# A change to a kernel

A Trainium2 kernel in raw Bass. Each change is traced through the code before it is run; then its result is given, and at the end why.

## The inputs

The reference program's inputs, by name, type and shape:

~~~text
x: float32 [64, 256, 256]
adj: int32 [256, 256]
L0_gnn_mlp1_w: float32 [256, 512]
L0_gnn_mlp1_b: float32 [512]
L0_gnn_mlp2_w: float32 [512, 256]
L0_gnn_mlp2_b: float32 [256]
L0_gnn_W_fc: float32 [512, 512]
L0_gnn_a_fc: float32 [1024, 1]
L0_gnn_W_hand: float32 [256, 256]
L0_gnn_a_hand: float32 [512, 1]
L0_ffn_attention_mask: float32 [8, 1, 1, 4096]
L0_ffn_wr: float32 [256, 1]
L0_ffn_br: float32 [1]
L0_ffn_w1: float32 [256, 1024]
L0_ffn_b1: float32 [1024]
L0_ffn_w2: float32 [1024, 256]
L0_ffn_b2: float32 [256]
L1_gnn_W: float32 [256, 256]
L1_gnn_a: float32 [512, 1]
L1_ffn_W_in: float32 [256, 1160]
L1_ffn_conv_w: float32 [640, 4]
L1_ffn_conv_b: float32 [640]
L1_ffn_dt_bias: float32 [8]
L1_ffn_A_log: float32 [8]
L1_ffn_D: float32 [8]
L1_ffn_norm_w: float32 [512]
L1_ffn_W_out: float32 [512, 256]
L1_ffn_W_lin: float32 [256, 256]
L1_ffn_b_lin: float32 [256]
~~~

## The kernel

This version passes the check below. Parts that the changes do not touch are left out, as marked.

~~~python
from contextlib import ExitStack
import numpy as np
import concourse.bass as bass
from concourse import mybir
ALU = mybir.AluOpType
ACT = mybir.ActivationFunctionType
F32 = mybir.dt.float32
I32 = mybir.dt.int32
AX_X = mybir.AxisListType.X
P = 128
EPS = 1e-5
ALPHA = 0.2
# ... lines 13 to 15 left out
STEPS = {
    "tensor": [
        ("b_res", 1), ("b_bcast", 1), ("q_ffn2", 2), ("b_pturn", 1), ("q_scatter", 2), ("b_att", 1),
        ("m_xbc_a", 3), ("a_turn", 0), ("m_xbc_b", 3), ("m_da", 3), ("g_turn", 2), ("a_mlp1.0", 0),
        ("g_proj", 2), ("a_mlp1.1", 0), ("g_bcast", 2), ("m_cum_col", 3), ("a_fc.0", 0), ("a_fc.1", 0),
        ("a_bcast", 0), ("m_cb", 3), ("g_pturn", 2), ("q_route", 1), ("m_xrow", 3), ("g_att", 2),
        ("a_att.0", 0), ("a_att.1", 0), ("q_gather", 1), ("q_ffn1.0", 1), ("m_y.0", 3), ("m_y.1", 3),
        ("a_uturn", 0), ("q_ffn1.1", 1), ("m_yturn", 3), ("a_mlp2", 0), ("m_out", 3), ("m_turn", 2),
        ("b_proj", 0), ("m_z", 2),
    ],
    "scalar": [
        ("b_proj", 1), ("m_z", 3), ("m_dt_exp", 3), ("b_exp", 1), ("b_pturn", 1), ("b_att", 1), ("b_elu_b", 1),
        ("a_turn", 0), ("m_xbc_a", 3), ("m_xbc_b", 3), ("g_turn", 2), ("g_proj", 2), ("a_mlp1", 0),
        ("m_silu", 3), ("g_exp", 2), ("g_pturn", 2), ("a_factors", 0), ("q_route", 1), ("a_fcol", 0),
        ("m_xrow", 3), ("m_decay.0", 3), ("g_att", 2), ("a_att", 0), ("q_gather", 1), ("m_decay.1", 3),
        ("a_elu_b", 0), ("m_yturn", 3), ("q_gelu_a", 1), ("m_gated", 3), ("a_mlp2", 0), ("m_turn", 2),
        ("q_gelu_c", 1),
    ],
    "vector": [
        ("q_ffn2", 2), ("b_proj", 1), ("a_stats", 0), ("b_mask", 1), ("b_lrelu", 1), ("b_max", 1),
        ("q_scatter", 2), ("m_gate", 3), ("b_pturn", 1), ("q_x2", 2), ("g_stats", 2), ("a_norm", 0),
# ... lines 37 to 50 stand in the diff
        ("a_load", 0), ("m_spread", 3), ("a_residual", 0), ("m_store", 3),
    ],
}
def log1p_coefficients(degree):
    nodes = (1 + np.cos(np.pi * (np.arange(64) + 0.5) / 64)) / 18
    root = np.sqrt(nodes)
    return [float(c) for c in np.polynomial.polynomial.polyfit(nodes, np.arctanh(root) / root, degree)]
def gnn_ffn_mamba_kernel(nc, x, adj, mlp1_w, mlp1_b, mlp2_w, mlp2_b, W_fc, a_fc, W_hand, a_hand,
                         wr, br, w1, b1, w2, b2, gW, ga, W_in, conv_w, conv_b, dt_bias, A_log, D_skip,
                         norm_w, W_out, W_lin, b_lin, out):
    B, N, D = x.shape
    H = mlp1_w.shape[1]
    F = w1.shape[1]
    DI = W_out.shape[0]
    NH = D_skip.shape[0]
    HD = DI // NH
    DS = (conv_w.shape[0] - DI) // 2
    TAPS = conv_w.shape[1]
    U = N // P
    KD = D // P
    KH = H // P
    KF = F // P
    KI = DI // P
    KX = KI + 1
    TOPK = max(1, int(0.5 * N)) - 1
    PAD = TAPS - 1
# ... lines 77 to 80 left out
    with ExitStack() as ctx:
        def sb(name, shape, dt=F32):
            return ctx.enter_context(nc.sbuf_tensor(name, shape, dt))
# ... lines 84 to 100 left out
        w_in = sb("w_in", [P, KD, W_in.shape[1]])
        w_conv = sb("w_conv", [P, KX, TAPS])
        c_conv = sb("c_conv", [P, KX])
# ... lines 104 to 112 left out
        earlier = sb("earlier", [P, U, N])
# ... lines 114 to 172 left out
        rank = sb("rank", [P, U])
        pick = sb("pick", [P, U, P])
        pickT = sb("pickT", [P, N])
        selT = sb("selT", [P, KD, P])
        ga_ = sb("ga_", [P, KF, P])
        gsq = sb("gsq", [P, KF, P])
# ... lines 179 to 185 stand in the diff
        bT = sb("bT", [DS, N])
        cT = sb("cT", [DS, N])
        dt_raw = sb("dt_raw", [P, U * NH])
        dt_a = sb("dt_a", [P, U * NH])
        dt_e = sb("dt_e", [P, U * NH])
        dt_p = sb("dt_p", [P, U * NH])
# ... lines 192 to 196 left out
        cumcol = sb("cumcol", [P, U, NH])
        cumB = sb("cumB", [P, NH, N])
        dec0 = sb("dec0", [P, NH, N])
        dec1 = sb("dec1", [P, NH, P])
# ... lines 201 to 215 left out
        M0, M1, M2 = bank("M0"), bank("M1"), bank("M2")
        def two(b):
            return b[:, :].rearrange("p (u n) -> p u n", u=2)
        def rows1(half, u, extra=0):
            return (A0, A1)[u][:, 0:D + extra] if half == 0 else A2[:, u * D:(u + 1) * D]
        NAMES = """a_stats a_rstd a_xn a_xT_ps a_xT  q_stats q_rstd q_xn
            g_stats g_rstd g_xn g_xT_ps g_xT  m_stats m_rstd m_xn m_xT_ps m_xT
            o1_ps o1_ready h1_ps h1_a h1_b f1_ready fb_ps top_ready gcol_ready
            arg_ready args_ready fac_ready bd_ready low_ready p1_ready y1_ps r1_ready e1_ready e1m_ready
            e1x_ready u1_ready u1T_ps z1_ready o2_ps o2_ready x1_ready
            b_h_ps b_hp b_fc b_fb_ps b_sc b_lr b_nmax b_pr b_pT_ps b_pT b_rr b_y_ps b_ea b_eb b_ec b_ue
            res_ps v1_ready
            g_h_ps g_hp g_fc g_fb_ps g_sc g_lr g_nmax g_pr g_pT_ps g_pT g_rr g_y_ps g_ea g_eb g_ue
# ... lines 229 to 237 stand in the diff
        x0_loaded = sem("x0_loaded")
        cum_stored = sem("cum_stored")
        cum_spread = sem("cum_spread")
        out_stored = sem("out_stored")
# ... lines 242 to 248 stand in the diff
        a_gat_b = yg
        w_out_s = dec0[:, 0:KI, 0:D]
        w_outT = dec0[:, KI:KI + KD + 2, 0:D]
        w_lin_s = ygT[:, 0:KD, 0:D]
        a_log_s = dt_a[:, 0:NH]
        with nc.Block() as setup:
# ... lines 255 to 259 left out
            loads.append((adj_i.bitcast(I32), adj.rearrange("(u p) n -> p u n", p=P)))
# ... lines 261 to 274 left out
            loads.append((w_conv[:], conv_w.rearrange("(k p) t -> p k t", p=P)))
# ... lines 276 to 285 left out
            loads.append((c_conv[:], col(conv_b, KX)))
# ... lines 287 to 295 left out
            def _(sp):
                with nc.allow_non_contiguous_dma("parameters, once"):
                    for dst, src in loads:
                        sp.dma_start(dst, src).then_inc(LD, 16)
# ... lines 300 to 326 left out
            def _(v):
# ... lines 328 to 335 left out
                done(nc.vector.tensor_scalar(adj_f, adj_i.bitcast(I32), 0, None, ALU.is_gt))
                settle()
                done(nc.vector.tensor_scalar(mask0[:], adj_f, -1.0, NEG, ALU.add, ALU.mult))
                settle()
                done(nc.vector.tensor_reduce(rs["g"][:], adj_f, AX_X, ALU.add))
# ... lines 341 to 345 left out
                for u in range(U):
                    done(nc.vector.tensor_scalar(mask1[:, u, :], mask0[:, u, :], nmax["g"][:, u:u + 1], None, ALU.add))
# ... lines 348 to 365 left out
                for m in range(KD):
                    v.wait_ge(PEs, m + 1)
                    done(nc.vector.tensor_copy(w_outT[:, 2 * m:2 * m + 2, :].rearrange("p a n -> p (a n)"),
                                               (A0, A1)[m][:, :]))
                v.wait_ge(PEs, KD + 1)
                for t in range(KI):
# ... lines 372 to 378 stand in the diff
                act.wait_ge(LD, 16 * len(loads))
                nc.scalar.activation(dt_e[:, 0:NH], a_log_s, ACT.Exp).then_inc(AC, 1)
            @setup.tensor
            def _(pe):
                pe.wait_ge(LD, 16 * len(loads))
                pe.wait_ge(PL, 3)
# ... lines 385 to 391 left out
                for t in range(KI):
                    for m in range(KD):
                        last = nc.tensor.matmul((M0, M1)[t // 2][:, (t % 2) * D:(t % 2 + 1) * D],
# ... lines 395 to 397 left out
        def turns(eng, name, steps):
# ... lines 399 to 401 left out
            def turn(t):
                for step, lag in order:
                    b = t - lag
                    if not (isinstance(b, int) and not 1 <= b <= B):
# ... lines 406 to 412 left out
        def parts(name, step, count):
            return {f"{name}.{i}": lambda b, i=i: step(b, i) for i in range(count)}
        def nth(b, per, i):
            return b * per - (per - i)
        def before(eng, semaphore, b):
            if not (isinstance(b, int) and b < 2):
                eng.wait_ge(semaphore, b - 1)
        block = ctx.enter_context(nc.Block())
        @block.sync
        def _(sp):
            def a_load(b):
                before(sp, S["a_xn"], b)
                sp.dma_start(x_in[:], x[b - 1].rearrange("(u p) d -> p u d", p=P)).then_inc(x_loaded, 16)
            def a_residual(b):
                before(sp, S["x1_ready"], b)
                sp.dma_start(x0[:], x[b - 1].rearrange("(u p) d -> p u d", p=P)).then_inc(x0_loaded, 16)
            def m_spread(b):
# ... lines 430 to 432 left out
                sp.dma_start(cumB[:], cum_dram.partition_broadcast(P)).then_inc(cum_spread, 16)
# ... lines 434 to 440 left out
        def _(pool):
# ... lines 442 to 444 left out
            def gate(semaphore, b, part=0):
                after(semaphore, b)
                c = GATES.setdefault((semaphore.name, part), len(GATES))
                nc.gpsimd.tensor_tensor(gate_cols[:, c:c + 1], ones[:, 0:1], ones[:, 0:1], ALU.add)
            def rstd_of(k):
                def step(b):
                    after(S[f"{k}_stats"], nth(b, 2, 2))
                    nc.gpsimd.tensor_tensor(var[k][:], mv[k][:, :, 1], epsilon[:], ALU.add).then_inc(S[f"{k}_rstd"], 1)
                    after(S[f"{k}_rstd"], nth(b, 2, 1))
                    nc.gpsimd.tensor_tensor(rstd[k][:], var[k][:], power[:], ALU.pow).then_inc(S[f"{k}_rstd"], 1)
                return step
            def a_elu_a(b):
                gate(S["e1_ready"], b)
                nc.gpsimd.tensor_scalar(e1m[:], e1[:], 1.0, None, ALU.min).then_inc(S["e1m_ready"], 1)
            def clip(k):
                def step(b):
                    gate(S[f"{k}_ea"], b)
                    nc.gpsimd.tensor_scalar(eb[k][:], ea[k][:], 1.0, None, ALU.min).then_inc(S[f"{k}_eb"], 1)
                return step
            def q_turn(b):
                if not (isinstance(b, int) and b < 2):
                    gate(S["x2_ready"], b - 1)
                after(S["q_xn"], b)
                nc.gpsimd.tensor_tensor(xs[:], x1[:], xn["q"][:], ALU.add).then_inc(S["xs_ready"], 1)
            def q_gelu_b(b):
                gate(S["gsq_ready"], b)
                nc.gpsimd.tensor_scalar(gpl[:], gsq[:], GELU_CUBE, 1.0, ALU.mult, ALU.add).then_inc(S["gpl_ready"], 1)
            def m_turn(b):
                if not (isinstance(b, int) and b < 2):
                    gate(out_stored, 16 * (b - 1))
                after(S["m_xn"], b)
                nc.gpsimd.tensor_tensor(x3b[:], x3[:], c_lin[:, None, :].to_broadcast([P, U, D]),
                                        ALU.add).then_inc(S["x3b_ready"], 1)
            def m_dt(b):
                after(S["dt_copied"], b)
                nc.gpsimd.tensor_tensor(dt_a[:], dt_raw[:], c_dt[:, :, :].rearrange("p u h -> p (u h)"),
                                        ALU.add).then_inc(S["dt_a_ready"], 1)
            CHAIN = 13
            def m_dt_log(b):
                gate(S["dt_e_ready"], b)
                w = dt_w
                links = [
                    lambda: nc.gpsimd.tensor_tensor(w[0][:], dt_e[:], twos[:], ALU.add),
# ... lines 488 to 491 left out
                    lambda: nc.gpsimd.tensor_tensor(w[5][:], w[4][:], log_c[:, 3, :], ALU.add),
                    lambda: nc.gpsimd.tensor_tensor(w[6][:], w[5][:], w[3][:], ALU.mult),
                    lambda: nc.gpsimd.tensor_tensor(w[7][:], w[6][:], log_c[:, 2, :], ALU.add),
                    lambda: nc.gpsimd.tensor_tensor(w[8][:], w[7][:], w[3][:], ALU.mult),
                    lambda: nc.gpsimd.tensor_tensor(w[9][:], w[8][:], log_c[:, 1, :], ALU.add),
                    lambda: nc.gpsimd.tensor_tensor(w[10][:], w[9][:], w[3][:], ALU.mult),
                    lambda: nc.gpsimd.tensor_tensor(w[11][:], w[10][:], log_c[:, 0, :], ALU.add),
# ... lines 499 to 501 left out
                for i, link in enumerate(links):
                    if i:
                        pool.wait_ge(S["dt_chain"], nth(b, CHAIN, i))
                    link().then_inc(S["dt_chain"], 1)
                after(S["dt_chain"], b * CHAIN)
                nc.gpsimd.tensor_tensor(dt[:, :, :].rearrange("p u h -> p (u h)"), w[12][:], dt_p[:],
                                        ALU.add).then_inc(S["dt_ready"], 1)
            def m_da(b):
# ... lines 510 to 523 stand in the diff
                nc.gpsimd.tensor_tensor(xdt[:, :, :].rearrange("p u (h d) -> p (u h) d", h=NH), heads,
                                        dt8[:, :, :].rearrange("p u h -> p (u h)")[:, :, None]
                                        .to_broadcast([P, U * NH, HD]), ALU.mult).then_inc(S["xdt_ready"], 1)
                after(S["xdt_ready"], b)
                for u in range(U):
                    last = nc.gpsimd.tensor_tensor(xr[:, u, :].rearrange("p (h d) -> p h d", h=NH),
                                                   xr[:, u, :].rearrange("p (h d) -> p h d", h=NH),
                                                   d_row[:, :, None].to_broadcast([P, NH, HD]), ALU.mult)
                last.then_inc(S["dx_ready"], 1)
            def m_rms(b):
                gate(S["ss_ready"], b)
                nc.gpsimd.tensor_scalar(ms[:], ss[:], 1.0 / DI, 4.0 * EPS, ALU.mult, ALU.add)\
                    .then_inc(S["rms_ready"], 1)
                after(S["rms_ready"], nth(b, 2, 1))
                nc.gpsimd.tensor_tensor(rms[:], ms[:], power[:], ALU.pow).then_inc(S["rms_ready"], 1)
# ... lines 539 to 545 stand in the diff
            def evac_T(k, src):
                def step(b):
                    act.wait_ge(S[f"{k}_xT_ps"], b)
                    nc.scalar.copy(xT[k][:], two(src)).then_inc(S[f"{k}_xT"], 1)
                return step
            def a_mlp1(b):
                for ps, i, m0 in ((A1, 1, 0), (A2, 2, 2)):
                    act.wait_ge(S["o1_ps"], nth(b, 2, i))
                    for m in (m0, m0 + 1):
                        last = nc.scalar.activation(o1T[:, m, :], ps[:, (m - m0) * N:(m - m0 + 1) * N], ACT.Relu,
                                                    bias=c_mlp1[:, m:m + 1])
                last.then_inc(S["o1_ready"], 1)
            def a_fcol(b):
                act.wait_ge(S["f1_ready"], b)
                for u in range(U):
                    last = nc.scalar.activation(h1[:, u, 0, 0:D], (A0, A1)[u][:, 0:D], ACT.Identity, bias=1.0)
                last.then_inc(S["h1_a"], 1)
            def a_factors(b):
                act.wait_ge(S["gcol_ready"], b)
                nc.scalar.activation(bcol[:], gcol[:], ACT.Exp)
                nc.scalar.activation(dcol[:], gcol[:], ACT.Exp, scale=ALPHA).then_inc(S["bd_ready"], 1)
                act.wait_ge(S["args_ready"], b)
                nc.scalar.activation(fac[:], args[:], ACT.Exp).then_inc(S["fac_ready"], 1)
                act.wait_ge(S["fac_ready"], b)
                act.wait_ge(S["bd_ready"], b)
                for u in range(U):
                    last = nc.scalar.activation(low[:, u, :], fac[:, 1, :], ACT.Copy, scale=dcol[:, u:u + 1])
                last.then_inc(S["low_ready"], 1)
            def a_att(b):
                act.wait_ge(S["r1_ready"], b)
                for half in range(H // D):
                    act.wait_ge(S["y1_ps"], nth(b, 2, half + 1))
                    for u in range(U):
                        last = nc.scalar.activation(e1[:, u, half * D:(half + 1) * D], rows1(half, u), ACT.Exp,
                                                    bias=-1.0, scale=r1[:, u:u + 1])
                last.then_inc(S["e1_ready"], 1)
            def a_elu_b(b):
                act.wait_ge(S["e1m_ready"], b)
                nc.scalar.activation(e1x[:], e1m[:], ACT.Exp, bias=-1.0).then_inc(S["e1x_ready"], 1)
            def a_mlp2(b):
                act.wait_ge(S["o2_ps"], b)
                for m in range(KD):
                    last = nc.scalar.activation(o2T[:, m, :], A1[:, m * N:(m + 1) * N], ACT.Relu,
                                                bias=c_mlp2[:, m:m + 1])
                last.then_inc(S["o2_ready"], 1)
            def proj(k, banks):
                def step(b):
                    act.wait_ge(S[f"{k}_fc"], b)
                    for u in range(U):
                        last = nc.scalar.activation(hp[k][:, u, :], banks[u][:, 0:D], ACT.Identity, bias=1.0)
                    last.then_inc(S[f"{k}_hp"], 1)
                return step
            def softmax(k):
                def step(b):
                    act.wait_ge(S[f"{k}_nmax"], b)
                    for u in range(U):
                        last = nc.scalar.activation(pr[k][:, u, :], lr[k][:, u, :], ACT.Exp,
                                                    bias=nmax[k][:, u:u + 1], accum_out=rs[k][:, u:u + 1])
                    last.then_inc(S[f"{k}_pr"], 1)
                return step
            def pturn(k, ps):
                def step(b):
                    act.wait_ge(S[f"{k}_pT_ps"], b)
                    nc.scalar.copy(pT[k][:], two(ps)).then_inc(S[f"{k}_pT"], 1)
                return step
            def elu_exp(k, ps):
                def step(b):
                    act.wait_ge(S[f"{k}_y_ps"], b)
                    act.wait_ge(S[f"{k}_rr"], b)
                    for u in range(U):
                        last = nc.scalar.activation(ea[k][:, u, :], two(ps)[:, u, :], ACT.Exp, bias=-1.0,
                                                    scale=rr[k][:, u:u + 1])
                    last.then_inc(S[f"{k}_ea"], 1)
                return step
            def b_elu_b(b):
                act.wait_ge(S["b_eb"], b)
                nc.scalar.activation(ec[:], eb["b"][:], ACT.Exp, bias=-1.0).then_inc(S["b_ec"], 1)
            def q_route(b):
                act.wait_ge(S["w_ps"], b)
                nc.scalar.activation(wrow[:], Q0[:, 0:N], ACT.Identity, bias=c_route[:, 0:1])\
                    .then_inc(S["wrow_ready"], 1)
            def q_gather(b):
                act.wait_ge(S["sel_ps"], b)
                nc.scalar.copy(pickT[:], Q0[:, 0:N])
                nc.scalar.copy(selT[:], Q0[:, N:].rearrange("p (k r) -> p k r", k=KD)).then_inc(S["sel_ready"], 1)
            def q_gelu_a(b):
                act.wait_ge(S["ga_ready"], b)
                nc.scalar.activation(gsq[:], ga_[:], ACT.Square).then_inc(S["gsq_ready"], 1)
# ... lines 634 to 647 stand in the diff
                act.wait_ge(S["dt_abs"], b)
                nc.scalar.activation(dt_p[:], dt_a[:], ACT.Relu)
                nc.scalar.activation(dt_e[:], dt_w[13][:], ACT.Exp, scale=-1.0).then_inc(S["dt_e_ready"], 1)
            def m_silu(b):
                act.wait_ge(S["conv"], nth(b, 3, 3))
                before(act, S["ss_ready"], b)
                nc.scalar.activation(th[:], acc[:], ACT.Tanh, scale=0.5).then_inc(S["th_ready"], 1)
            def m_z(b):
                for u in range(U):
                    act.wait_ge(S["z_ps"], nth(b, 3, u + 1))
                    last = nc.scalar.copy(dt_raw[:, u * NH:(u + 1) * NH], (M1, M0)[u][:, D:D + NH])
                    if u == U - 1:
                        last.then_inc(S["dt_copied"], 1)
                    nc.scalar.activation(tz[:, u, 0:D], (M1, M0)[u][:, 0:D], ACT.Tanh, scale=0.5)\
                        .then_inc(S["tz_ready"], 1)
                act.wait_ge(S["z_ps"], nth(b, 3, 3))
                nc.scalar.activation(tz[:, :, D:], two(M2), ACT.Tanh, scale=0.5).then_inc(S["tz_ready"], 1)
            def m_xrow(b):
                for u in range(U):
                    act.wait_ge(S["xr_ps"], nth(b, 2, u + 1))
# ... lines 668 to 676 stand in the diff
                    last = nc.scalar.activation(ysq[:, u, :], yg[:, u, :], ACT.Square, accum_out=ss[:, u:u + 1])
                last.then_inc(S["ss_ready"], 1)
            def m_yturn(b):
                for i, ps in ((1, M0), (2, M1)):
                    act.wait_ge(S["yT_ps"], nth(b, 2, i))
                    last = nc.scalar.copy(ygT[:, 2 * i - 2:2 * i, :], two(ps))
                last.then_inc(S["yT_ready"], 1)
            turns(nc.scalar, "scalar", dict(
                a_turn=evac_T("a", A0), g_turn=evac_T("g", Q0), m_turn=evac_T("m", M0),
                a_mlp1=a_mlp1, a_fcol=a_fcol, a_factors=a_factors, a_att=a_att, a_elu_b=a_elu_b, a_mlp2=a_mlp2,
                b_proj=proj("b", (A0, A2)), g_proj=proj("g", (Q0, Q1)),
                b_exp=softmax("b"), g_exp=softmax("g"), b_pturn=pturn("b", A2), g_pturn=pturn("g", Q1),
# ... lines 689 to 691 left out
                **parts("m_decay", m_decay, 2), m_xrow=m_xrow, m_gated=m_gated, m_yturn=m_yturn))
        @block.vector
        def _(v):
            def stats(k, src, ready):
                def step(b):
                    v.wait_ge(*((x_loaded, 16 * b) if ready is None else (S[ready], b)))
                    for u in range(U):
                        last = nc.vector.bn_stats(bn[k][:, u, :], src[:, u, :])
                    last.then_inc(S[f"{k}_stats"], 1)
                    v.wait_ge(S[f"{k}_stats"], nth(b, 2, 1))
# ... lines 702 to 706 left out
            def norm(k, src):
                def step(b):
                    v.wait_ge(S[f"{k}_rstd"], nth(b, 2, 2))
                    for u in range(U):
                        last = nc.vector.tensor_scalar(xn[k][:, u, :], src[:, u, :], mv[k][:, u, 0:1],
                                                       rstd[k][:, u:u + 1], ALU.subtract, ALU.mult)
                    last.then_inc(S[f"{k}_xn"], 1)
                return step
            def a_fc(b):
                v.wait_ge(S["h1_ps"], nth(b, 2, 1))
                nc.vector.tensor_scalar(h1[:, :, 1, 0:D], two(A2), 1.0, None, ALU.add).then_inc(S["h1_b"], 1)
            def a_fcol(b):
                v.wait_ge(S["h1_ps"], nth(b, 2, 2))
# ... lines 720 to 722 left out
            def a_maxima(b):
# ... lines 724 to 726 left out
                nc.vector.tensor_scalar(arg[:], A2[:, 0:N], top[:, 0:1], 1.0 - ALPHA, ALU.add, ALU.mult)\
                    .then_inc(S["arg_ready"], 1)
                nc.vector.tensor_scalar(gcol[:], f1[:, :, 1], top[:, 0:1], None, ALU.subtract)\
# ... lines 730 to 734 left out
            def a_probs(b):
# ... lines 736 to 740 left out
            def a_att(b):
                v.wait_ge(S["y1_ps"], nth(b, 2, 1))
# ... lines 743 to 745 left out
            def a_elu_c(b):
# ... lines 747 to 754 left out
            def a_uturn(b):
                for i, ps, c in ((1, A2, 0), (2, A0, 2)):
                    v.wait_ge(S["u1T_ps"], nth(b, 2, i))
                    last = nc.vector.scalar_tensor_tensor(out=z1T[:, c:c + 2, :].rearrange("p c n -> p (c n)"), in0=ps[:, :],
                                                   scalar=-1.0, in1=o1T[:, c:c + 2, :].rearrange("p c n -> p (c n)"),
                                                          op0=ALU.add, op1=ALU.add)
# ... lines 761 to 768 left out
            def mask(k, ps, m):
                def step(b):
                    v.wait_ge(S[f"{k}_fb_ps"], b)
                    for u in range(U):
                        last = nc.vector.scalar_tensor_tensor(out=sc[k][:, u, :], in0=m[:, u, :],
                                                              scalar=fc[k][:, u, 0:1], in1=ps[:, N:2 * N],
                                                              op0=ALU.add, op1=ALU.add)
# ... lines 776 to 794 left out
            def elu_max(k, ps, e, ready):
                def step(b):
                    v.wait_ge(S[ready], b)
                    for u in range(U):
                        last = nc.vector.scalar_tensor_tensor(out=ue[k][:, u, :], in0=two(ps)[:, u, :],
# ... lines 800 to 803 left out
            def b_x1(b):
                v.wait_ge(S["b_ue"], b)
                v.wait_ge(S["res_ps"], b)
                nc.vector.scalar_tensor_tensor(out=v1[:, :, :].rearrange("p u d -> p (u d)"), in0=A1[:, :], scalar=-1.0,
                                               in1=ue["b"][:, :, :].rearrange("p u d -> p (u d)"), op0=ALU.add,
                                               op1=ALU.add).then_inc(S["v1_ready"], 1)
                v.wait_ge(S["v1_ready"], b)
                v.wait_ge(x0_loaded, 16 * b)
                before(v, S["xs_ready"], b)
                nc.vector.scalar_tensor_tensor(out=x1[:], in0=v1[:], scalar=0.0, in1=x0[:], op0=ALU.max, op1=ALU.add)\
                    .then_inc(S["x1_ready"], 1)
            def g_x3(b):
                v.wait_ge(S["g_ue"], b)
                before(v, S["x3b_ready"], b)
                nc.vector.scalar_tensor_tensor(out=x3[:], in0=ue["g"][:], scalar=-1.0, in1=x2[:], op0=ALU.add,
                                               op1=ALU.add).then_inc(S["x3_ready"], 1)
# ... lines 820 to 826 left out
            def q_route_col(b):
# ... lines 828 to 833 left out
            def q_rank(b):
                v.wait_ge(S["wcol_ready"], b)
                spare = gsq[:, :, :].rearrange("p (a c) r -> p a (c r)", a=4)
                for u in range(U):
                    nc.vector.tensor_scalar(spare[:, 2 * u, :], wrow[:], wcol[:, u:u + 1], None,
                                            ALU.is_gt, ALU.add, accum_out=above[:, u:u + 1])
# ... lines 840 to 845 left out
                nc.vector.tensor_tensor(rank[:], above[:], ties[:], ALU.add).then_inc(S["rank_ready"], 1)
# ... lines 847 to 850 left out
            def q_gelu_a(b):
                for i, ps, k in ((1, Q0, 0), (2, Q1, KF // 2)):
                    v.wait_ge(S["up_ps"], nth(b, 2, i))
                    last = nc.vector.tensor_tensor(ga_[:, k:k + KF // 2, :], ps[:, :].rearrange("p (k r) -> p k r", r=P),
                                                   c_up[:, k:k + KF // 2, None].to_broadcast([P, KF // 2, P]), ALU.add)
# ... lines 856 to 859 left out
            def q_ffn2(b):
                v.wait_ge(S["gt_ready"], b)
                nc.vector.scalar_tensor_tensor(out=gl[:], in0=gt[:], scalar=1.0, in1=ga_[:], op0=ALU.add, op1=ALU.mult)\
                    .then_inc(S["gl_ready"], 1)
            def q_scatter(b):
                v.wait_ge(S["yff_ps"], b)
                nc.vector.tensor_tensor(yff[:], Q0[:, 0:D], c_down[:], ALU.add).then_inc(S["yff_ready"], 1)
            def q_x2(b):
                v.wait_ge(S["sc_ps"], b)
                v.wait_ge(S["xs_ready"], b)
                for u in range(U):
                    last = nc.vector.scalar_tensor_tensor(out=x2[:, u, :], in0=two(Q1)[:, u, :], scalar=wcol[:, u:u + 1],
# ... lines 872 to 886 stand in the diff
                c = acc
                nc.vector.scalar_tensor_tensor(out=xc[:, 0:KI, :], in0=th[:, 0:KI, :], scalar=1.0, in1=c[:, 0:KI, :],
                                               op0=ALU.add, op1=ALU.mult)
                nc.vector.scalar_tensor_tensor(out=bT[:], in0=th[0:DS, KI, :], scalar=1.0, in1=c[0:DS, KI, :],
                                               op0=ALU.add, op1=ALU.mult)
                nc.vector.scalar_tensor_tensor(out=cT[:], in0=th[DS:, KI, :], scalar=1.0, in1=c[DS:, KI, :],
# ... lines 893 to 898 stand in the diff
                v.wait_ge(S["cumc_ps"], b)
                nc.vector.tensor_copy(cumcol[:], M1[:, 0:U * P].rearrange("p (u h) -> p u h", u=U)[:, :, 0:NH])\
                    .then_inc(S["cumcol_ready"], 1)
            def m_cb(b):
                v.wait_ge(S["cb_ps"], b)
                nc.vector.tensor_tensor(cb[:], M1[:, 0:N + P], causal[:], ALU.mult).then_inc(S["cb_ready"], 1)
            def m_gate(b):
                for i, (cols, z) in enumerate(((tz[:, 0, 0:D], M1[:, 0:D]), (tz[:, 1, 0:D], M0[:, 0:D]),
                                               (tz[:, :, D:], two(M2)))):
                    v.wait_ge(S["tz_ready"], nth(b, 3, i + 1))
# ... lines 909 to 927 stand in the diff
                nc.vector.tensor_tensor(xr[:, u, :], (M1, M2)[u][:, :], xr[:, u, :], ALU.add)\
                    .then_inc(S["ysum"], 1)
                v.wait_ge(S["ysum"], nth(b, 2, u + 1))
                nc.vector.tensor_tensor(yg[:, u, :], xr[:, u, :], gz[:, u, :], ALU.mult)\
                    .then_inc(S["yg_ready"], 1)
            def m_out(b):
                v.wait_ge(S["out_ps"], b)
                v.wait_ge(S["rms_ready"], nth(b, 2, 2))
                v.wait_ge(S["x3b_ready"], b)
                for u in range(U):
                    last = nc.vector.scalar_tensor_tensor(out=x4[:, u, :], in0=two(M2)[:, u, :], scalar=rms[:, u:u + 1],
                                                          in1=x3b[:, u, :], op0=ALU.mult, op1=ALU.add)
                last.then_inc(S["x4_ready"], 1)
            turns(nc.vector, "vector", dict(
                a_stats=stats("a", x_in, None), q_stats=stats("q", x1, "x1_ready"),
                g_stats=stats("g", x2, "x2_ready"), m_stats=stats("m", x3, "x3_ready"),
                a_norm=norm("a", x_in), q_norm=norm("q", x1), g_norm=norm("g", x2), m_norm=norm("m", x3),
                a_fc=a_fc, a_fcol=a_fcol, a_maxima=a_maxima, a_probs=a_probs, a_att=a_att, a_elu_c=a_elu_c,
                a_uturn=a_uturn, b_proj=fcol("b", (A0, A2)), g_proj=fcol("g", (Q0, Q1)), b_mask=mask("b", A0, mask0),
                g_mask=mask("g", Q0, mask1), b_lrelu=lrelu("b"), g_lrelu=lrelu("g"),
                b_max=rowmax("b"), g_max=rowmax("g"), b_pturn=rowsum("b"),
                g_pturn=rowsum("g"), b_elu_c=elu_max("b", A2, ec, "b_ec"), g_elu_b=elu_max("g", Q1, eb["g"], "g_eb"),
                b_x1=b_x1, g_x3=g_x3, q_route=q_route, q_route_col=q_route_col, q_rank=q_rank,
# ... lines 951 to 957 stand in the diff
            def spread_column(row, column):
                return nc.tensor.transpose(row, column.to_broadcast([P, P]), ident[:])
            def turn_rows(k, ps, freed=None):
                def step(b):
                    pe.wait_ge(S[f"{k}_xn"], b)
                    if freed is not None:
                        before(pe, S[freed], b)
                    for c in range(KD):
                        for u in range(U):
                            last = nc.tensor.transpose(ps[:, c * N + u * P:c * N + (u + 1) * P],
# ... lines 968 to 970 left out
            def a_mlp1(b, i):
                pe.wait_ge(S["a_xT"], b)
                before(pe, S[("v1_ready", "b_ue")[i]], b)
                ps, m0 = ((A1, 0), (A2, 2))[i]
                for m in (m0, m0 + 1):
                    for k in range(KD):
                        last = nc.tensor.matmul(ps[:, (m - m0) * N:(m - m0 + 1) * N],
# ... lines 978 to 996 left out
            def a_att(b, half):
# ... lines 998 to 1005 left out
            def a_uturn(b):
                pe.wait_ge(S["u1_ready"], b)
                for ps, c0 in ((A2, 0), (A0, 2)):
                    for c in (c0, c0 + 1):
                        for u in range(U):
                            last = nc.tensor.transpose(ps[:, (c - c0) * N + u * P:(c - c0) * N + (u + 1) * P],
# ... lines 1012 to 1020 left out
            def proj(k, ready, src, w, banks):
                def step(b):
                    pe.wait_ge(S[ready], b)
                    for u in range(U):
                        for c in range(KD):
                            last = nc.tensor.matmul(banks[u][:, 0:D + 2], src[:, c, u * P:(u + 1) * P], w[:, c, :],
# ... lines 1027 to 1029 left out
            def bcast(k, ps):
                def step(b):
                    pe.wait_ge(S[f"{k}_hp"], b)
                    for u in range(U):
                        last = spread_column(ps[:, N + u * P:N + (u + 1) * P], fc[k][:, u, 1:2])
# ... lines 1035 to 1043 left out
            def pturn(k, ps):
                def step(b):
                    pe.wait_ge(S[f"{k}_pr"], b)
                    for j in range(U):
                        for u in range(U):
                            last = nc.tensor.transpose(ps[:, j * N + u * P:j * N + (u + 1) * P],
# ... lines 1050 to 1052 left out
            def att(k, ps):
                def step(b):
                    pe.wait_ge(S[f"{k}_pT"], b)
                    pe.wait_ge(S[f"{k}_hp"], b)
                    for u in range(U):
                        for j in range(U):
                            last = nc.tensor.matmul(ps[:, u * D:(u + 1) * D], pT[k][:, j, u * P:(u + 1) * P],
# ... lines 1060 to 1062 left out
            def q_route(b):
                pe.wait_ge(S["wsum_ready"], b)
                before(pe, S["g_sc"], b)
# ... lines 1066 to 1077 left out
            def q_ffn1(b, i):
                pe.wait_ge(S["sel_ready"], b)
                if i:
                    before(pe, S["g_ue"], b)
                ps, m0 = ((Q0, 0), (Q1, KF // 2))[i]
                for m in range(m0, m0 + KF // 2):
                    for c in range(KD):
                        last = nc.tensor.matmul(ps[:, (m - m0) * P:(m - m0 + 1) * P], w_up[:, c, m * P:(m + 1) * P],
# ... lines 1086 to 1098 left out
            def xbc_tile(ps, at, k):
                for c in range(KD):
                    last = nc.tensor.matmul(ps[:, at:at + N], w_in[:, c, X0 + k * P:X0 + (k + 1) * P], xT["m"][:, c, :],
                                            start=(c == 0), stop=(c == KD - 1))
                return last
            def m_xbc_a(b):
                pe.wait_ge(S["gz_ready"], nth(b, 3, 1))
                xbc_tile(M1, N, 4).then_inc(S["xbc_ps"], 1)
                pe.wait_ge(S["gz_ready"], nth(b, 3, 3))
                xbc_tile(M2, 0, 0)
                xbc_tile(M2, N, 1).then_inc(S["xbc_ps"], 1)
            def m_xbc_b(b):
                xbc_tile(M0, 0, 2)
                xbc_tile(M0, N, 3).then_inc(S["xbc_ps"], 1)
            def m_z(b):
                pe.wait_ge(S["m_xT"], b)
                for u in range(U):
                    for c in range(KD):
                        last = nc.tensor.matmul((M1, M0)[u][:, 0:D + NH], xT["m"][:, c, u * P:(u + 1) * P],
                                                w_in[:, c, Z0:Z0 + D + NH], start=(c == 0), stop=(c == KD - 1))
                    last.then_inc(S["z_ps"], 1)
                before(pe, S["x4_ready"], b)
                for u in range(U):
                    for c in range(KD):
                        last = nc.tensor.matmul(M2[:, u * D:(u + 1) * D], xT["m"][:, c, u * P:(u + 1) * P],
                                                w_in[:, c, Z1:Z1 + DI - D], start=(c == 0), stop=(c == KD - 1))
# ... lines 1125 to 1131 stand in the diff
            def m_cum_col(b):
                pe.wait_ge(S["cumT_ready"], b)
                for u in range(U):
                    last = nc.tensor.transpose(M1[:, u * P:(u + 1) * P], cumT[:, u * P:(u + 1) * P], ident[:])
                last.then_inc(S["cumc_ps"], 1)
            def m_cb(b):
                pe.wait_ge(S["xc_ready"], b)
                pe.wait_ge(S["cumcol_ready"], b)
                nc.tensor.matmul(M1[:, 0:N], bT[:, 0:P], cT[:, :], start=True, stop=True)
                nc.tensor.matmul(M1[:, N:N + P], bT[:, P:], cT[:, P:], start=True, stop=True).then_inc(S["cb_ps"], 1)
# ... lines 1142 to 1148 stand in the diff
                    last.then_inc(S["xr_ps"], 1)
            def m_y(b, u):
                pe.wait_ge(S["mix_ready"], nth(b, 2, u + 1))
                pe.wait_ge(S["xdt_ready"], b)
                for h in range(NH):
                    for s in range(u + 1):
                        lhsT = dec0[:, h, u * P:(u + 1) * P] if s == 0 else dec1[:, h, :]
                        last = nc.tensor.matmul((M1, M2)[u][:, h * HD:(h + 1) * HD], lhsT,
                                                xdt[:, s, h * HD:(h + 1) * HD], start=(s == 0), stop=(s == u))
                last.then_inc(S["y_ps"], 1)
            def m_yturn(b):
                pe.wait_ge(S["yg_ready"], nth(b, 2, 2))
                for ps, c0 in ((M0, 0), (M1, 2)):
                    for c in (c0, c0 + 1):
                        for u in range(U):
                            last = nc.tensor.transpose(ps[:, (c - c0) * N + u * P:(c - c0) * N + (u + 1) * P],
                                                       yg[:, u, c * P:(c + 1) * P], ident[:])
                    last.then_inc(S["yT_ps"], 1)
            def m_out(b):
                pe.wait_ge(S["yT_ready"], b)
                for u in range(U):
                    for c in range(KI):
                        last = nc.tensor.matmul(M2[:, u * D:(u + 1) * D], ygT[:, c, u * P:(u + 1) * P], w_comb[:, c, :],
                                                start=(c == 0), stop=(c == KI - 1))
                last.then_inc(S["out_ps"], 1)
            turns(nc.tensor, "tensor", dict(
                a_turn=turn_rows("a", A0, "b_sc"), g_turn=turn_rows("g", Q0),
                m_turn=turn_rows("m", M0, "yT_ready"), **parts("a_mlp1", a_mlp1, 2), **parts("a_fc", a_fc, 2),
                a_bcast=a_bcast, **parts("a_att", a_att, H // D), a_uturn=a_uturn,
                a_mlp2=a_mlp2, b_proj=proj("b", "o2_ready", o2T, w_hand, (A0, A2)),
                g_proj=proj("g", "g_xT", xT["g"], w_gat, (Q0, Q1)), b_res=b_res, b_bcast=bcast("b", A0),
                g_bcast=bcast("g", Q0), b_pturn=pturn("b", A2), g_pturn=pturn("g", Q1), b_att=att("b", A2),
                g_att=att("g", Q1), q_route=q_route, q_gather=q_gather, **parts("q_ffn1", q_ffn1, 2),
                q_ffn2=q_ffn2, q_scatter=q_scatter, m_xbc_a=m_xbc_a, m_xbc_b=m_xbc_b, m_z=m_z, m_da=m_da,
                m_cum_col=m_cum_col, m_cb=m_cb, m_xrow=m_xrow, **parts("m_y", m_y, U), m_yturn=m_yturn, m_out=m_out))
# ... lines 1184 to 1187 left out
def kernel(**inputs):
# ... lines 1189 to 1194 left out
    for name in _INS:
        a = _np.ascontiguousarray(inputs[name])
        arrays[f"in_{name}"] = a
        args.append(nc.dram_tensor(f"in_{name}", a.shape, _mybir.dt.from_np(a.dtype), kind="ExternalInput").ap())
    args.append(nc.dram_tensor("out_0", inputs["x"].shape, F32, kind="ExternalOutput").ap())
# ... lines 1200 to 1202 left out
~~~

## The check

Each version is built for the chip and then run in the instruction-level simulator with its race detector on. The run must end, and the outputs must be finite and agree with the reference within bounds. A version can fail by a data race, a semaphore race, a deadlock, NaN or inf, wrong values, a read of memory that it has not written, or a refusal by the build. The simulator fills memory that was never written with NaN and refuses most reads of bytes that still belong to an earlier tile.

## Change 1, to the kernel above

~~~diff
--- before.py
+++ after.py
@@ -37,14 +37,14 @@
         ("b_elu_c", 1), ("g_norm", 2), ("b_x1", 1), ("m_scan", 3), ("q_stats", 1), ("m_conv_b.0", 3),
         ("g_proj", 2), ("m_conv_b.1", 3), ("g_mask", 2), ("m_conv_b.2", 3), ("g_lrelu", 2), ("q_norm", 1),
         ("a_fc", 0), ("m_cum_col", 3), ("g_max", 2), ("m_silu", 3), ("a_fcol", 0), ("q_route", 1),
-        ("g_pturn", 2), ("a_maxima", 0), ("m_decay.0", 3), ("a_probs", 0), ("q_route_col", 1), ("m_cb", 3),
-        ("q_rank", 1), ("a_att", 0), ("m_decay.1", 3), ("m_mix.0", 3), ("m_mix.1", 3), ("a_elu_c", 0),
+        ("g_pturn", 2), ("a_maxima", 0), ("a_probs", 0), ("q_route_col", 1), ("m_cb", 3),
+        ("q_rank", 1), ("a_att", 0), ("m_mix.0", 3), ("m_mix.1", 3), ("a_elu_c", 0),
         ("g_elu_b", 2), ("m_y.0", 3), ("m_y.1", 3), ("a_uturn", 0), ("g_x3", 2), ("m_stats", 2),
         ("q_gelu_a", 1), ("m_norm", 2), ("q_gelu_b", 1), ("m_out", 3),
     ],
     "gpsimd": [
         ("m_dt", 3), ("a_norm", 0), ("m_dt_log", 3), ("b_elu_a", 1), ("g_norm", 2), ("m_da", 3),
-        ("m_conv_a", 3), ("q_norm", 1), ("q_turn", 1), ("m_xrow", 3), ("a_elu_a", 0), ("g_elu_a", 2),
+        ("q_norm", 1), ("q_turn", 1), ("m_xrow", 3), ("a_elu_a", 0), ("g_elu_a", 2),
         ("m_turn", 3), ("m_norm", 2), ("q_gelu_b", 1), ("m_rms", 3),
     ],
     "sync": [
@@ -179,7 +179,7 @@
         gpl = gq = gt = gl = gsq
         yff = sb("yff", [P, D])
         xs = sb("xs", [P, U, D])
-        xbc = sb("xbc", [P, KX, PAD + N])
+        bc_in = sb("bc_in", [P, PAD + N])
         acc = sb("acc", [P, KX, N])
         th = sb("th", [P, KX, N])
         xc = acc
@@ -229,9 +229,9 @@
             wsum_ready w_ps wrow_ready wcol_ready counts_ready rank_ready pick_ready sel_ps sel_ready
             up_ps ga_ready gsq_ready gpl_ready gq_ready gt_ready gl_ready yff_ps yff_ready sc_ps xs_ready
             x2_ready x3_ready
-            xbc_ps xbc_ready acc_ready conv th_ready xc_ready
+            xbc_ps acc_ready conv th_ready xc_ready
             dt_copied dt_a_ready dt_abs dt_e_ready dt_chain dt_ready dA_ps cumT_ready cumc_ps cumcol_ready
-            cb_ps cb_ready z_ps tz_ready gz_ready xr_ps xr_ready xdt_ready dx_ready decarg_ready dec_ready mix_ready
+            cb_ps cb_ready z_ps tz_ready gz_ready xr_ps xr_ready xdt_ready dx_ready fall_ready dec0_ready dec1_ready mix_ready
             y_ps ysum yg_ready ss_ready da_ready rms_ready yT_ps yT_ready out_ps x3b_ready x4_ready"""
         S = {name: sem(name) for name in NAMES.split()}
         x_loaded = sem("x_loaded")
@@ -242,7 +242,7 @@
         consts = sem("consts")
         setup_sem = [sem(f"setup{i}") for i in range(5)]
         DV, PL, PEs, AC, LD = setup_sem
-        adj_i = xbc[:, 0:2, 0:N]
+        adj_i = acc[:, 0:2, :]
         adj_f = th[:, 0:2, :]
         a_fc_b = e1
         a_hand_b = u1
@@ -372,7 +372,7 @@
                     done(nc.vector.tensor_scalar(w_comb[:, t, :], (M0, M1)[t // 2][:, (t % 2) * D:(t % 2 + 1) * D],
                                                  n_col[:, t:t + 1], None, ALU.mult))
                 settle()
-                nc.vector.memset(xbc[:, :, 0:PAD], 0.0).then_inc(consts, 1)
+                nc.vector.memset(bc_in[:, 0:PAD], 0.0).then_inc(consts, 1)
             DV_TURNED = 2 + 3 + U + 2 * (KH + KD + KD) + 2 + 1 + U + KD
             @setup.scalar
             def _(act):
@@ -510,14 +510,6 @@
                 after(S["dt_ready"], b)
                 nc.gpsimd.tensor_tensor(dA[:], dt[:], a_row[:], ALU.mult)
                 nc.gpsimd.tensor_scalar(dt8[:], dt[:], 0.125, None, ALU.mult).then_inc(S["da_ready"], 1)
-            def m_conv_a(b):
-                for c, i in ((4, 1), (0, 2), (2, 3)):
-                    gate(S["xbc_ready"], nth(b, 3, i), i)
-                    for k in range(c, min(c + 2, KX)):
-                        last = nc.gpsimd.tensor_scalar(acc[:, k, :], xbc[:, k, PAD:PAD + N],
-                                                       w_conv[:, k, PAD:PAD + 1], c_conv[:, k:k + 1],
-                                                       ALU.mult, ALU.add)
-                last.then_inc(S["acc_ready"], 1)
             def m_xrow(b):
                 after(S["xr_ready"], b)
                 heads = xr[:, :, :].rearrange("p u (h d) -> p (u h) d", h=NH)
@@ -539,7 +531,7 @@
             turns(nc.gpsimd, "gpsimd", dict(
                 a_norm=rstd_of("a"), q_norm=rstd_of("q"), g_norm=rstd_of("g"), m_norm=rstd_of("m"),
                 a_elu_a=a_elu_a, b_elu_a=clip("b"), g_elu_a=clip("g"), q_turn=q_turn, q_gelu_b=q_gelu_b,
-                m_turn=m_turn, m_dt=m_dt, m_dt_log=m_dt_log, m_da=m_da, m_conv_a=m_conv_a, m_xrow=m_xrow,
+                m_turn=m_turn, m_dt=m_dt, m_dt_log=m_dt_log, m_da=m_da, m_xrow=m_xrow,
                 m_rms=m_rms))
         @block.scalar
         def _(act):
@@ -634,14 +626,23 @@
             def q_gelu_c(b):
                 act.wait_ge(S["gq_ready"], b)
                 nc.scalar.activation(gt[:], gq[:], ACT.Tanh, scale=GELU_SCALE).then_inc(S["gt_ready"], 1)
+            def first_tap(k, src):
+                return nc.scalar.activation(acc[:, k, :], src, ACT.Identity, bias=c_conv[:, k:k + 1],
+                                            scale=w_conv[:, k, PAD:PAD + 1])
             def m_xbc_a(b):
+                before(act, S["xc_ready"], b)
                 act.wait_ge(S["xbc_ps"], nth(b, 3, 1))
-                nc.scalar.copy(xbc[:, 4, PAD:], M1[:, N:2 * N]).then_inc(S["xbc_ready"], 1)
+                first_tap(4, M1[:, N:2 * N])
+                nc.scalar.copy(bc_in[:, PAD:], M1[:, N:2 * N]).then_inc(S["acc_ready"], 1)
+                if not (isinstance(b, int) and b < 2):
+                    act.wait_ge(S["xr_ps"], nth(b, 2, 0))
                 act.wait_ge(S["xbc_ps"], nth(b, 3, 2))
-                nc.scalar.copy(xbc[:, 0:2, PAD:], two(M2)).then_inc(S["xbc_ready"], 1)
+                first_tap(0, M2[:, 0:N])
+                first_tap(1, M2[:, N:]).then_inc(S["acc_ready"], 1)
             def m_xbc_b(b):
                 act.wait_ge(S["xbc_ps"], nth(b, 3, 3))
-                nc.scalar.copy(xbc[:, 2:4, PAD:], two(M0)).then_inc(S["xbc_ready"], 1)
+                first_tap(2, M0[:, 0:N])
+                first_tap(3, M0[:, N:]).then_inc(S["acc_ready"], 1)
             def m_dt_exp(b):
                 act.wait_ge(S["dt_a_ready"], b)
                 nc.scalar.activation(dt_w[13][:], dt_a[:], ACT.Abs).then_inc(S["dt_abs"], 1)
@@ -668,9 +669,17 @@
                     last = nc.scalar.copy(xr[:, u, :], (M2, M0)[u][:, :])
                 last.then_inc(S["xr_ready"], 1)
             def m_decay(b, i):
-                act.wait_ge(S["decarg_ready"], nth(b, 2, i + 1))
-                dec = (dec0, dec1)[i]
-                nc.scalar.activation(dec[:], dec[:], ACT.Exp).then_inc(S["dec_ready"], 1)
+                act.wait_ge(S["cumcol_ready"], b)
+                act.wait_ge(cum_spread, 16 * b)
+                if not (isinstance(b, int) and b < 2):
+                    act.wait_ge(S["y_ps"], nth(b, 2, 0))
+                dec, columns = ((dec0, cumB), (dec1, cumB[:, :, P:]))[i]
+                for h in range(NH):
+                    last = nc.scalar.activation(dec[:, h, :], columns[:, h, :], ACT.Relu, bias=cumcol[:, i, h:h + 1],
+                                                scale=-1.0)
+                last.then_inc(S["fall_ready"], 1)
+                act.wait_ge(S["fall_ready"], nth(b, 2, i + 1))
+                nc.scalar.activation(dec[:], dec[:], ACT.Exp, scale=-1.0)                    .then_inc(S[("dec0_ready", "dec1_ready")[i]], 1)
             def m_gated(b):
                 for u in range(U):
                     act.wait_ge(S["yg_ready"], nth(b, 2, u + 1))
@@ -872,15 +881,19 @@
                                                           in1=xs[:, u, :], op0=ALU.mult, op1=ALU.add)
                 last.then_inc(S["x2_ready"], 1)
             def m_conv_b(b, i):
-                if i == 0:
-                    v.wait_ge(S["acc_ready"], b)
-                else:
+                if i:
                     v.wait_ge(S["conv"], nth(b, 3, i))
                 tap = PAD - 1 - i
-                for k in range(KX):
-                    last = nc.vector.scalar_tensor_tensor(out=acc[:, k, :], in0=xbc[:, k, tap:tap + N],
-                                                          scalar=w_conv[:, k, tap:tap + 1], in1=acc[:, k, :],
-                                                          op0=ALU.mult, op1=ALU.add)
+                late = PAD - tap
+                for part, tiles in ((1, ((4, None),)), (2, ((0, M2[:, 0:N]), (1, M2[:, N:]))),
+                                    (3, ((2, M0[:, 0:N]), (3, M0[:, N:])))):
+                    if i == 0:
+                        v.wait_ge(S["acc_ready"], nth(b, 3, part))
+                    for k, ps in tiles:
+                        src = bc_in[:, tap + late:tap + N] if ps is None else ps[:, 0:N - late]
+                        last = nc.vector.scalar_tensor_tensor(out=acc[:, k, late:], in0=src,
+                                                              scalar=w_conv[:, k, tap:tap + 1], in1=acc[:, k, late:],
+                                                              op0=ALU.mult, op1=ALU.add)
                 last.then_inc(S["conv"], 1)
             def m_silu(b):
                 v.wait_ge(S["th_ready"], b)
@@ -893,6 +906,7 @@
                                                op0=ALU.add, op1=ALU.mult).then_inc(S["xc_ready"], 1)
             def m_scan(b):
                 v.wait_ge(S["dA_ps"], b)
+                before(v, S["dec1_ready"], b)
                 nc.vector.tensor_tensor_scan(cumT[0:NH, :], ones[0:NH, :], M1[0:NH, 0:N], 0.0, ALU.mult, ALU.add)\
                     .then_inc(S["cumT_ready"], 1)
             def m_cum_col(b):
@@ -909,19 +923,11 @@
                     nc.vector.scalar_tensor_tensor(out=cols, in0=cols, scalar=1.0, in1=z, op0=ALU.add,
                                                    op1=ALU.mult).then_inc(S["gz_ready"], 1)
             def m_mix(b, i):
-                v.wait_ge(S["dec_ready"], nth(b, 2, i + 1))
+                v.wait_ge(S[("dec0_ready", "dec1_ready")[i]], b)
                 v.wait_ge(S["cb_ready"], b)
                 dec, c_b = ((dec0, cb[:, None, 0:N]), (dec1, cb[:, None, N:]))[i]
                 nc.vector.tensor_tensor(dec[:], dec[:], c_b.to_broadcast([P, NH, c_b.shape[-1]]), ALU.mult)\
                     .then_inc(S["mix_ready"], 1)
-            def m_decay(b, i):
-                v.wait_ge(S["cumcol_ready"], b)
-                v.wait_ge(cum_spread, 16 * b)
-                dec, columns = ((dec0, cumB), (dec1, cumB[:, :, P:]))[i]
-                for h in range(NH):
-                    last = nc.vector.tensor_scalar(dec[:, h, :], columns[:, h, :], cumcol[:, i, h:h + 1], 0.0,
-                                                   ALU.subtract, ALU.min)
-                last.then_inc(S["decarg_ready"], 1)
             def m_y(b, u):
                 v.wait_ge(S["dx_ready"], b)
                 v.wait_ge(S["y_ps"], nth(b, 2, u + 1))
@@ -951,7 +957,7 @@
                 q_gelu_a=q_gelu_a, q_gelu_b=q_gelu_b,
                 q_ffn2=q_ffn2, q_scatter=q_scatter, q_x2=q_x2, **parts("m_conv_b", m_conv_b, PAD), m_silu=m_silu,
                 m_scan=m_scan,
-                m_cum_col=m_cum_col, m_cb=m_cb, m_gate=m_gate, **parts("m_decay", m_decay, 2),
+                m_cum_col=m_cum_col, m_cb=m_cb, m_gate=m_gate,
                 **parts("m_mix", m_mix, 2), **parts("m_y", m_y, U), m_out=m_out))
         @block.tensor
         def _(pe):
@@ -1125,7 +1131,7 @@
                 last.then_inc(S["z_ps"], 1)
             def m_da(b):
                 pe.wait_ge(S["da_ready"], b)
-                pe.wait_ge(S["xbc_ready"], nth(b, 3, 1))
+                pe.wait_ge(S["acc_ready"], nth(b, 3, 1))
                 for u in range(U):
                     last = nc.tensor.transpose(M1[0:NH, u * P:(u + 1) * P], dA[:, u, :], ident[:])
                 last.then_inc(S["dA_ps"], 1)
@@ -1142,7 +1148,6 @@
             def m_xrow(b):
                 pe.wait_ge(S["xc_ready"], b)
                 for u in range(U):
-                    pe.wait_ge(S["xbc_ready"], nth(b, 3, u + 2))
                     for c in range(KI):
                         last = nc.tensor.transpose((M2, M0)[u][:, c * P:(c + 1) * P], xc[:, c, u * P:(u + 1) * P],
                                                    ident[:])
~~~

### Trace

1. The hunks, in order.
   - STEPS: vector loses `m_decay.0/.1`, gpsimd loses `m_conv_a`.
   - `xbc` becomes `bc_in` [P, PAD+N].
   - Names: `xbc_ready`, `decarg_ready`, `dec_ready` go; `fall_ready`, `dec0_ready`, `dec1_ready` come.
   - `adj_i` moves to `acc[:, 0:2, :]`; the memset moves to `bc_in`.
   - gpsimd `m_conv_a` is removed.
   - scalar gains `first_tap` and reads M1, M2, M0 into `acc`, with three `acc_ready` increments.
   - scalar `m_decay` computes Relu, then Exp.
   - vector `m_conv_b` reads `bc_in`, M2, M0; `m_scan` gains a wait; `m_mix` waits on the new names; vector `m_decay` goes.
   - tensor `m_da` waits on `acc_ready`; `m_xrow` loses a wait.

2. Convolution arithmetic. `two` splits a 512-word bank in two, so N=256. The old term was `xbc[:, k, tap:tap+N]` with zeros in the first PAD columns. With PAD-1-i = tap, `late` = 1+i. Trip i=0: output columns 1 to 255, source `ps[:, 0:255]`. A middle trip, i=1: output from 2, source `0:254`. In general `ps[:, 0:N-late]` against `acc[:, k, late:]` has equal lengths and adds x[n-late]. For tile 4, `bc_in[:, tap+late:tap+N]` starts at PAD, so it is x[0:N-late]. The omitted columns were products with zero. The pad memset is no longer read. Values agree.

3. Operands of that instruction: one PSUM tensor (`ps`), one SBUF tensor (`acc`), an SBUF pointer scalar. The Trainium skill's PSUM page says a VectorE instruction may take at most one tensor input from PSUM; the limit is kept. Output and in1 are the same columns. `first_tap` is an ACTIVATE with [P,1] bias and scale, which that engine takes as pointers, and it reads PSUM into SBUF.

4. Is `acc` ready when vector adds? Scalar increments `acc_ready` after tile 4 and its copy (3b-2), after tiles 0,1 (3b-1), after 2,3 (3b). Vector trip i=0 waits `nth(b, 3, part)`: b=1 gives 1, 2, 3; b=2 gives 4, 5, 6. The unsignalled `first_tap(4)` precedes the signalled copy on the same strict-FIFO queue. Trips i=1 and later wait `conv` at 3b-3+i, signalled by the last tile of the preceding trip. All `acc_ready` increments come from scalar alone. Ordered.

5. Who still uses `acc` (also `xc`) when scalar rewrites it for batch b? Vector `m_silu` reads and writes it and ends in `xc_ready`; scalar waits `xc_ready` ≥ b-1 first. Tensor `m_xrow` transposes tiles 0 to 3 and increments `xr_ps` twice per batch; before tiles 0,1 scalar waits `nth(b, 2, 0)` = 2b-2, so 2 for b=2. Tiles 2,3 come later on the same queue. Tile 4 is not transposed by `m_xrow` (c runs over KI). The tanh reading `acc` is on scalar itself; its `th_ready` comes before `xc_ready` b-1, which scalar waits for. `bc_in` was last read by the preceding batch's conv, before `xc_ready` b-1. Closed.

6. Can PSUM engines meet in one bank? Scalar finishes M2 before `acc_ready` 3b-1, and vector opens M2 after it; meanwhile scalar reads M0, another bank. Vector opens M0 after 3b. Tensor next writes M1 in `m_da`, after `acc_ready` 3b-2, which follows both M1 reads. Tensor next writes M2 and M0 in `m_xrow`, after `xc_ready` ≥ b; that follows `th_ready`, which follows `conv` 3b, which follows every scalar and vector read of these banks. The removed `xbc_ready` waits are thus implied. `m_y.1` on M2 and `m_yturn` on M0 come later in the tensor queue. No meeting.

7. Decay values. Old: exp(min(cumB - cumcol, 0)). New: Relu(-cumB + cumcol) = max(cumcol - cumB, 0), then Exp with scale -1 gives the same number, never above 1. For i=1 `columns` is `cumB[:, :, P:]`, 128 wide, as is `dec1`. No infinity arises.

8. Does scalar `m_decay` read and write safely? It waits `cumcol_ready` b and `cum_spread` 16b, the waits the removed vector block carried. `dec0/dec1` of batch b-1 are read last by tensor `m_y`, and for b=2 scalar waits `y_ps` ≥ 2; vector's mix write precedes that through `mix_ready`. `fall_ready` goes 2b-1 then 2b, each waited before the in-place Exp. `dec0_ready` and `dec1_ready` rise once per batch, and `m_mix` waits b on each.

9. `cumcol` and `cumB` were formerly read by vector, whose own order and waits protected them. Is that lost? `m_scan` now waits `dec1_ready` ≥ b-1; that signal follows all Relu reads of both halves on scalar. `m_cum_col` comes after `m_scan` on vector, so `cumcol` is safe. `m_spread`'s waits (430 to 432) are left out; the spread carries the batch's cumulative sums, which `m_scan` produces, so it comes after that wait if the left-out waits cover `m_scan`'s `cumT_ready`. Closed as far as printed.

10. Deadlock? Vector `m_scan` of batch b needs `dec1_ready` of b-1, made one turn earlier. Scalar `m_xbc_a` needs `xc_ready` and `xr_ps` of b-1, also a turn earlier. Within a turn, scalar `m_decay.0` needs `m_cum_col`, which vector reaches before `m_silu`. Scalar reaches `m_decay.1` after `q_gather`, which needs vector `q_rank`; vector has `q_rank` and `a_att` before `m_mix.0`. Tensor has `q_gather` before `m_y.0`. Scalar `a_att` needs `r1_ready`; the vector and tensor `a_att` steps stand before `m_mix` and `m_y`, and vector `a_probs` no longer sits behind the decay. Vector conv needs scalar `m_xbc_b`, which stands before `g_turn`, while vector reaches `g_proj` after `m_conv_b.0`; tensor issues `m_xbc_b` early. No cycle.

11. Waits lost with gpsimd `m_conv_a`. Does the later `m_xrow` lean on them for `xdt`? It waits `xr_ready` b, which follows tensor `m_xrow` of b, itself after `m_y` of b-1 in the tensor queue; the skill's TensorE page says matmuls complete in program order. `dA` is rewritten after `dt_ready` b, which descends from `z_ps` b, issued after the preceding `m_da`. Fine. The gate table only shrinks.

12. Setup: `adj_i` in `acc` is [P, 2, N], the shape of the load with U=2; `adj_f` is in `th`, a different buffer. The printed aliases put no other staging in `acc`, and the main block comes after setup. Space shrinks by four tiles of `xbc`.

13. Weighing: no fault found. The riskiest new access is vector's repeated reading of M2 and M0 straight from PSUM, closed by `pe.wait_ge(S["xc_ready"], b)` in `m_xrow`; next is scalar's reading of `cumcol` and `cumB`, closed by `before(v, S["dec1_ready"], b)`. The forecast is a pass, with the left-out sync lines as the remaining doubt.

Verdict before the run: it passes the check (chance of passing: 88 in 100).

### Result

The version passed the check.

## Why change 1 passed

A near version failed with a data race:

~~~text
PsumBankConflict: PSUM bank conflict (core 0): PE WRITE(M1) and the earlier Activation READ(M1) both use PSUM bank 6, partitions 0-31, and nothing orders them: the earlier instruction is Activation instruction #112 and engine PE is only synchronized with Activation instructions through #111.
Prior Instruction I-941 : ACT Activation out=[dt.float32@acc_set+1024:[[1280, 128], [1, 256]]] in=[dt.float32@M1_set+256:[[512, 128], [1, 256]], dt.float32@c_conv_set+4:[[5, 128], [1, 1]], dt.float32@w_conv_set+19:[[20, 128], [1, 1]], 0] func=ActivationFunctionType.Identity  update:S[acc_ready]++1
[cut]
~~~

From that version to this one (the hunks that bear on the fault; 4 others are left out):

~~~diff
--- before.py
+++ after.py
@@ -633,8 +633,8 @@
                 before(act, S["xc_ready"], b)
                 act.wait_ge(S["xbc_ps"], nth(b, 3, 1))
-                nc.scalar.copy(bc_in[:, PAD:], M1[:, N:2 * N]).then_inc(S["xbc_ready"], 1)
-                first_tap(4, M1[:, N:2 * N]).then_inc(S["acc_ready"], 1)
+                first_tap(4, M1[:, N:2 * N])
+                nc.scalar.copy(bc_in[:, PAD:], M1[:, N:2 * N]).then_inc(S["acc_ready"], 1)
                 if not (isinstance(b, int) and b < 2):
-                    act.wait_ge(S["xr_ps"], nth(b, 2, 2))
+                    act.wait_ge(S["xr_ps"], nth(b, 2, 0))
                 act.wait_ge(S["xbc_ps"], nth(b, 3, 2))
                 first_tap(0, M2[:, 0:N])
@@ -1130,5 +1132,5 @@
             def m_da(b):
                 pe.wait_ge(S["da_ready"], b)
-                pe.wait_ge(S["xbc_ready"], b)
+                pe.wait_ge(S["acc_ready"], nth(b, 3, 1))
                 for u in range(U):
                     last = nc.tensor.transpose(M1[0:NH, u * P:(u + 1) * P], dA[:, u, :], ident[:])
~~~

The tightest place is PSUM bank M1, which scalar reads twice in `m_xbc_a`: `first_tap(4, M1[:, N:2 * N])` and the copy into `bc_in`. The tensor engine then overwrites M1 with the `m_da` transposes. In the passing version the tap comes first, the copy carries the first `acc_ready` increment, and `m_da` waits `pe.wait_ge(S["acc_ready"], nth(b, 3, 1))`, which is 3b-2. That count arrives only once both reads are done.

The near version issued the copy first with the `xbc_ready` increment, then the tap, while `m_da`, besides `da_ready`, waited only `S["xbc_ready"], b`. Its message fits. The unordered read is an Activation with `acc_set+1024` (tile 4 at 256 columns), `c_conv_set+4` and `w_conv_set+19`: the tap. PE was synchronized only through #111, likely the copy, and the read is #112. The PE write is cut off, so `m_da` is the likely one.

The rule is the message's: two engines on one bank and partition range must be ordered. The skill's PSUM page agrees and calls for guarding by bank and quadrant. It says ScalarE queues are strict FIFO, so an increment on the later read covers the earlier one.

The near version's `nth(b, 2, 2)` wait on `xr_ps` equals 2b, which the same batch's later work must supply. Its effect is not shown in the message; `nth(b, 2, 0)` gives 2b-2.

On a chip. No chip run of this version is shown, and a pass in the simulator leaves that open.

The trace in hindsight. Step 6 decided it: "Tensor next writes M1 in `m_da`, after `acc_ready` 3b-2, which follows both M1 reads." Step 4 supplied the recount of 3b-2, 3b-1 and 3b, and the point that the unsignalled tap precedes the signalled copy. Step 13 named the M2 and M0 reads as riskiest, whereas the near version broke at M1, which step 6 had already closed. Step 9 rested partly on the left-out `m_spread` waits, and the result settles that doubt for the simulator. It likewise confirms that step 10 overlooked no cycle.

To carry over. When an engine gains a second read of a PSUM bank, check that the semaphore the next writer waits on is incremented by the last of the reads, or by an instruction ordered after it, and not by an earlier one on the same queue.
